# Moving the one-hot destination selection from the vector engine to the scalar engine in the edge loop, with a float32 destination table, a smaller feature ring and a retimed query schedule

A Trainium2 kernel in raw Bass, reviewed for correctness before it was run.

## The reference

~~~python
import numpy as np
import jax
import jax.numpy as jnp
def _softmax(x, axis=-1):
    return jax.nn.softmax(x, axis=axis)
def _gelu(x):
    return jax.nn.gelu(x, approximate=True)
def _silu(x):
    return jax.nn.silu(x)
def _sigmoid(x):
    return jax.nn.sigmoid(x)
def _layernorm(x, axis=-1, eps=1e-05):
    m = jnp.mean(x, axis=axis, keepdims=True)
    v = jnp.var(x, axis=axis, keepdims=True)
    return (x - m) / jnp.sqrt(v + eps)
def _scatter_add(tgt, idx, src, axis=0):
    return tgt.at[idx].add(src)
def _segment_sum(src, seg, n):
    return jax.ops.segment_sum(src, seg, n)
kernel_name = 'mk_gps_d1_gnn_r8_3eda02'
def setup_inputs(seed: int=0):
    np.random.seed(seed)
    _w = jnp.asarray
    def _rec_inputs():
        import jax
        import jax.numpy as jnp
        _gk = jax.random.key(seed)
        x = -0.0003713 + 1 * jax.random.normal(jax.random.fold_in(_gk, 1), (6250, 256), jnp.float32)
        src = jax.random.randint(jax.random.fold_in(_gk, 2), (200000,), 0, 6250, jnp.int32)
        dst = jax.random.randint(jax.random.fold_in(_gk, 3), (200000,), 0, 6250, jnp.int32)
        _o = jnp.argsort(dst, stable=True)
        src = src[_o]
        dst = dst[_o]
        return (x, src, dst)
    x, src, dst = _rec_inputs()
    def _L0_gnn_setup():
        import jax, jax.numpy as jnp
        import numpy as np
        N = 6250
        E = 100000
        H = 8
        C = 32
        HS = H * C
        NEG_SLOPE = 0.2
        EPS = 1e-16
        key = jax.random.key(seed)
        ks = jax.random.split(key, 6)
        x = jax.random.normal(ks[0], (N, HS), dtype=jnp.float32)
        edge_index = jax.random.randint(ks[1], (2, E), 0, N, dtype=jnp.int64)
        W = jax.random.normal(ks[2], (HS, HS), dtype=jnp.float32) * (1.0 / np.sqrt(HS))
        att_src = jax.random.normal(ks[3], (H, C), dtype=jnp.float32) * (1.0 / np.sqrt(C))
        att_dst = jax.random.normal(ks[4], (H, C), dtype=jnp.float32) * (1.0 / np.sqrt(C))
        bias = jax.random.normal(ks[5], (HS,), dtype=jnp.float32) * 0.02
        return {'x': x, 'edge_index': edge_index, 'W': W, 'att_src': att_src, 'att_dst': att_dst, 'bias': bias}
    _L0_gnn_all = _L0_gnn_setup()
    _L0_gnn_in = {k: v for k, v in _L0_gnn_all.items() if k in ('W', 'att_src', 'att_dst', 'bias')}
    del _L0_gnn_all
    def _L0_mix_setup():
        import jax, jax.numpy as jnp
        import numpy as np
        A, Bc, Cc = (0.5, 1.0, 1.0)
        H = 8
        EPS = 1e-12
        def _normalize(t):
            n = jnp.linalg.norm(t, axis=-1, keepdims=True)
            return t / jnp.maximum(n, EPS)
        key = jax.random.key(seed)
        ks = jax.random.split(key, 5)
        B, N, C = (8, 256, 256)
        D = C // H
        x = jax.random.normal(ks[0], (B, N, C), dtype=jnp.float32)
        Wqkv = jax.random.normal(ks[1], (3 * H * D, C), dtype=jnp.float32) * 0.02
        bqkv = jnp.zeros((3 * H * D,), dtype=jnp.float32)
        Wproj = jax.random.normal(ks[2], (C, H * D), dtype=jnp.float32) * 0.02
        bproj = jnp.zeros((C,), dtype=jnp.float32)
        temperature = jnp.ones((1, H, 1, 1), dtype=jnp.float32)
        return {'x': x, 'Wqkv': Wqkv, 'bqkv': bqkv, 'Wproj': Wproj, 'bproj': bproj, 'temperature': temperature}
    _L0_mix_all = _L0_mix_setup()
    _L0_mix_in = {k: v for k, v in _L0_mix_all.items() if k in ('Wqkv', 'bqkv', 'Wproj', 'bproj', 'temperature')}
    del _L0_mix_all
    def _L0_ffn_setup():
        import jax, jax.numpy as jnp
        import numpy as np
        B, S, H, F, E, K = (8, 512, 256, 512, 16, 2)
        EPS = 1e-05
        key = jax.random.key(seed)
        ks = jax.random.split(key, 9)
        sc = 0.02
        return {'x': jax.random.normal(ks[0], (B, S, H), dtype=jnp.float32), 'gate_w': jax.random.normal(ks[1], (H, E), dtype=jnp.float32) * sc, 'gate_b': jnp.zeros((E,), dtype=jnp.float32), 'w1': jax.random.normal(ks[2], (E, H, F), dtype=jnp.float32) * sc, 'b1': jnp.zeros((E, F), dtype=jnp.float32), 'w2': jax.random.normal(ks[3], (E, F, H), dtype=jnp.float32) * sc, 'b2': jnp.zeros((E, H), dtype=jnp.float32), 'gamma': jnp.ones((H,), dtype=jnp.float32), 'beta': jnp.zeros((H,), dtype=jnp.float32)}
    _L0_ffn_all = _L0_ffn_setup()
    _L0_ffn_in = {k: v for k, v in _L0_ffn_all.items() if k in ('gate_w', 'gate_b', 'w1', 'b1', 'w2', 'b2', 'gamma', 'beta')}
    del _L0_ffn_all
    return {'x': x, 'src': src, 'dst': dst, 'L0_gnn_W': _L0_gnn_in['W'], 'L0_gnn_att_src': _L0_gnn_in['att_src'], 'L0_gnn_att_dst': _L0_gnn_in['att_dst'], 'L0_gnn_bias': _L0_gnn_in['bias'], 'L0_mix_Wqkv': _L0_mix_in['Wqkv'], 'L0_mix_bqkv': _L0_mix_in['bqkv'], 'L0_mix_Wproj': _L0_mix_in['Wproj'], 'L0_mix_bproj': _L0_mix_in['bproj'], 'L0_mix_temperature': _L0_mix_in['temperature'], 'L0_ffn_gate_w': _L0_ffn_in['gate_w'], 'L0_ffn_gate_b': _L0_ffn_in['gate_b'], 'L0_ffn_w1': _L0_ffn_in['w1'], 'L0_ffn_b1': _L0_ffn_in['b1'], 'L0_ffn_w2': _L0_ffn_in['w2'], 'L0_ffn_b2': _L0_ffn_in['b2'], 'L0_ffn_gamma': _L0_ffn_in['gamma'], 'L0_ffn_beta': _L0_ffn_in['beta']}
def reference(x, src, dst, L0_gnn_W, L0_gnn_att_src, L0_gnn_att_dst, L0_gnn_bias, L0_mix_Wqkv, L0_mix_bqkv, L0_mix_Wproj, L0_mix_bproj, L0_mix_temperature, L0_ffn_gate_w, L0_ffn_gate_b, L0_ffn_w1, L0_ffn_b1, L0_ffn_w2, L0_ffn_b2, L0_ffn_gamma, L0_ffn_beta):
    import jax
    import jax.numpy as jnp
    def _L0_gnn_ref(x, edge_index, W, att_src, att_dst, bias):
        import jax, jax.numpy as jnp
        import numpy as np
        N = 6250
        E = 100000
        H = 8
        C = 32
        HS = H * C
        NEG_SLOPE = 0.2
        EPS = 1e-16
        src, dst = (edge_index[0], edge_index[1])
        xw = (x @ W).reshape(N, H, C)
        a_src = jnp.einsum('nhc,hc->nh', xw, att_src)
        a_dst = jnp.einsum('nhc,hc->nh', xw, att_dst)
        e = a_src[src] + a_dst[dst]
        e = jax.nn.leaky_relu(e, NEG_SLOPE)
        m = jax.ops.segment_max(e, dst, num_segments=N)
        m = jnp.where(jnp.isfinite(m), m, 0.0)
        ex = jnp.exp(e - m[dst])
        denom = jax.ops.segment_sum(ex, dst, num_segments=N)
        alpha = ex / (denom[dst] + EPS)
        msg = xw[src] * alpha[:, :, None]
        out = jax.ops.segment_sum(msg, dst, num_segments=N)
        out = out.reshape(N, HS) + bias
        return jax.nn.relu(out)
    def _L0_mix_ref(x, Wqkv, bqkv, Wproj, bproj, temperature):
        import jax, jax.numpy as jnp
        import numpy as np
        A, Bc, Cc = (0.5, 1.0, 1.0)
        H = 8
        EPS = 1e-12
        def _normalize(t):
            n = jnp.linalg.norm(t, axis=-1, keepdims=True)
            return t / jnp.maximum(n, EPS)
        B, N, C = x.shape
        D = C // H
        scale = float(D) ** 0.25
        qkv = (x @ Wqkv.T + bqkv).reshape(B, N, 3, H, D)
        qkv = jnp.transpose(qkv, (2, 0, 3, 1, 4))
        q, k, v = (qkv[0], qkv[1], qkv[2])
        q = q * scale
        v1 = jnp.concatenate([jnp.ones((B, H, N, 1), dtype=v.dtype), v], axis=-1)
        qn = _normalize(q) * (scale * temperature)
        kn = _normalize(k) * scale
        vN = v1 / N
        kv_mod = jnp.einsum('bhni,bhnj,bhne->bhije', kn, kn, vN)
        kv = jnp.einsum('bhnd,bhne->bhde', kn, vN)
        vsum = jnp.sum(vN, axis=-2)[:, :, None, :]
        y = A * jnp.einsum('bhni,bhnj,bhije->bhne', qn, qn, kv_mod) + scale ** 2 * Bc * jnp.einsum('bhnd,bhde->bhne', qn, kv) + scale ** 4 * Cc * vsum
        y_norm, y = (y[..., :1], y[..., 1:])
        y = y / y_norm
        out = jnp.transpose(y, (0, 2, 1, 3)).reshape(B, N, H * D)
        return out @ Wproj.T + bproj
    def _L0_ffn_ref(x, gate_w, gate_b, w1, b1, w2, b2, gamma, beta):
        import jax, jax.numpy as jnp
        import numpy as np
        B, S, H, F, E, K = (8, 512, 256, 512, 16, 2)
        EPS = 1e-05
        gate_logits = x @ gate_w + gate_b
        topk_vals, topk_idx = jax.lax.top_k(gate_logits, K)
        topk_w = jax.nn.softmax(topk_vals, axis=-1)
        h = jax.nn.relu(jnp.einsum('bsh,ehf->bsef', x, w1) + b1)
        expert_out = jnp.einsum('bsef,efh->bseh', h, w2) + b2
        sel = jnp.take_along_axis(expert_out, topk_idx[:, :, :, None], axis=2)
        moe = jnp.sum(topk_w[..., None] * sel, axis=2)
        y = x + moe
        mu = jnp.mean(y, axis=-1, keepdims=True)
        var = jnp.var(y, axis=-1, keepdims=True)
        return (y - mu) / jnp.sqrt(var + EPS) * gamma + beta
    edge_index = jnp.stack([src, dst])
    xn = _layernorm(x, axis=-1)
    x = x + _L0_gnn_ref(xn, edge_index, L0_gnn_W, L0_gnn_att_src, L0_gnn_att_dst, L0_gnn_bias) + _L0_mix_ref(xn[None], L0_mix_Wqkv, L0_mix_bqkv, L0_mix_Wproj, L0_mix_bproj, L0_mix_temperature)[0]
    x = x + _L0_ffn_ref(_layernorm(x, axis=-1)[None], L0_ffn_gate_w, L0_ffn_gate_b, L0_ffn_w1, L0_ffn_b1, L0_ffn_w2, L0_ffn_b2, L0_ffn_gamma, L0_ffn_beta)[0]
    return x
_drawn_inputs = setup_inputs
def setup_inputs(seed=0):
    import zlib
    import numpy as np
    out = dict(_drawn_inputs(seed))
    spreads = {'L0_mix_bqkv': (0.0, 0.1),
     'L0_mix_bproj': (0.0, 0.1),
     'L0_mix_temperature': (1.0, 0.6),
     'L0_ffn_gate_b': (0.0, 0.1),
     'L0_ffn_b1': (0.0, 0.714),
     'L0_ffn_b2': (0.0, 0.1),
     'L0_ffn_gamma': (1.0, 0.2),
     'L0_ffn_beta': (0.0, 0.1)}
    factors = {'L0_gnn_bias': 3.544, 'L0_mix_Wqkv': 22.76}
    for name, (base, spread) in spreads.items():
        noise = np.random.default_rng([zlib.crc32(name.encode()), seed]).standard_normal(out[name].shape)
        drawn = base * np.exp(spread * noise) if base else spread * noise
        out[name] = jnp.asarray(drawn.astype(out[name].dtype))
    for name, factor in factors.items():
        out[name] = (out[name] * factor).astype(out[name].dtype)
    return out
~~~

## The kernel before

This version passed the check below.

Parts that the change does not touch are left out, as marked.

~~~python
from contextlib import ExitStack
import concourse.bass as bass
from concourse import mybir
F32 = mybir.dt.float32
BF16 = mybir.dt.bfloat16
I32 = mybir.dt.int32
U32 = mybir.dt.uint32
ALU = mybir.AluOpType
ACT = mybir.ActivationFunctionType
AXX = mybir.AxisListType.X
RMAX = bass.bass_isa.ReduceOp.max
P = 128
N = 6250
E = 200000
D = 256
H = 8
C = D // H
T = 50
NFULL = N // P
NREST = N - NFULL * P
BLOCKS = -(-N // P)
TILES_PER_CHUNK = 4
CHUNK = TILES_PER_CHUNK * P
CHUNKS = 392
STEPS = CHUNKS + BLOCKS - 1
ROW = D + H
V1 = C + 1
DIAGS = C // 2 + 1
HALF = H // 2
FEAT = (DIAGS - 1) * C
FCH = FEAT // P
WRAP = C + DIAGS - 1
NEXP, FF = 16, 512
SLOT_ROWS = 2 * P
SLOT_TILES = (2 * N - NEXP) // SLOT_ROWS + NEXP
EXP_TILES = -(-N // SLOT_ROWS) + 1
SPARE = NEXP * EXP_TILES
WR = 4
YR = 8
assert SLOT_TILES % WR == 0
LN_EPS = 1e-5
NORM_EPS = 1e-12
TINY = 1e-37
A_COEF, B_COEF, C_COEF = 0.5, 1.0, 1.0
SCALE = float(C) ** 0.25
SLOPE = 0.2
PAD_DST = 1 << 20
R = 4
OCT = 8
GT4 = 4
GW = GT4 * P
GROUPS_Q = -(-T // GT4)
LIST_CHUNKS = 8
LIST_TILES = T - 2
SPAN = 4 * OCT
TQ = (GROUPS_Q + 1) * GT4
SCR = 3
FR = 8
PIECES = ("T0 T1 P000 P001 P002 P003 G0 P010 P011 P012 P013 G1 N0 P020 P021 P022 P023 N1 P030 P031 P032 P033 S0 P100 P101 P102 P103 "
          "P110 P111 P112 P113 P120 P121 P122 P123 P130 P131 P132 P133 S1 O0 O1").split()
assert STEPS % OCT == 0 and GROUPS_Q * SPAN + OCT < STEPS and OCT % R == 0
assert LIST_TILES % 2 == 0 and LIST_TILES * LIST_CHUNKS <= E // CHUNK and CHUNKS % (2 * R) == 0 and CHUNKS * CHUNK >= E and CHUNKS == OCT * (T - 1)
def wait(eng, sem, value):
    if isinstance(value, int) and value <= 0:
        return
    eng.wait_ge(sem, value)
def pairs(eng, count, body):
    body(0, 0)
    body(1, 1)
    with eng.Fori(1, count // 2) as i:
        body(i * 2, 0)
        body(i * 2 + 1, 1)
def ring(eng, count, slots, body):
    for j in range(slots):
        body(j, j)
    with eng.Fori(1, count // slots) as i:
# ... lines 77 to 95 left out
def bcast_rows(ap, n):
    return ap.unsqueeze(0).broadcast_to([P, n])
def gps_layer(nc, x, src, dst, gnn_W, att_src, att_dst, gnn_bias, Wqkv, bqkv, Wproj, bproj, temperature,
              gate_w, gate_b, w1, b1, w2, b2, gamma, beta, out):
    top = ExitStack()
    def sb(name, shape, dt=F32, ctx=None):
        return (ctx or top).enter_context(nc.sbuf_tensor(name, shape, dt))
    def ps(name, shape, ctx):
        return ctx.enter_context(nc.psum_tensor(name, shape, F32))
    def sem(name, ctx=None):
        return (ctx or top).enter_context(nc.semaphore(name))
    with top:
        node_rows = nc.dram_tensor("node_rows", (T * P, ROW), F32).ap()
        qn_dram = nc.dram_tensor("qn_dram", (TQ * P, D), F32).ap()
        src_lists = nc.dram_tensor("src_lists", (P, CHUNKS, TILES_PER_CHUNK), I32).ap()
        dst_pad = nc.dram_tensor("dst_pad", (CHUNKS, CHUNK), I32).ap()
        dst_bc = nc.dram_tensor("dst_bc", (4 * P, CHUNK), BF16).ap()
        slot_x = nc.dram_tensor("slot_x", ((SPARE + 1) * SLOT_ROWS, D), F32).ap()
        slot_y = nc.dram_tensor("slot_y", (SLOT_TILES * SLOT_ROWS, D), F32).ap()
        b1_cols = nc.dram_tensor("b1_cols", (NEXP, P, FF // P), F32).ap()
# ... lines 116 to 119 left out
        iota_neg = sb("iota_neg", [P, 1])
        ones = sb("ones", [P, P])
        valid = sb("valid", [P, T])
        iota_bf = sb("iota_bf", [P, P], BF16)
        adm_parts = sb("adm_parts", [P, T, 3, 2 * H], BF16)
        b_gnn = sb("b_gnn", [P, D])
        acc = sb("acc", [P, T, ROW])
        early = ExitStack()
        wp_t = sb("wp_t", [P, 2, D], ctx=early)
        b_proj = sb("b_proj", [P, D], ctx=early)
        mix_w = sb("mix_w", [P, FCH, H, C], ctx=early)
        w_far = sb("w_far", [P, 2, P], ctx=early)
        w_lin = sb("w_lin", [P, 2, P], ctx=early)
        w_gram = sb("w_gram", [P, 2, P], ctx=early)
        k_col = sb("k_col", [P, 2], ctx=early)
        v_col = sb("v_col", [P, 2], ctx=early)
        c_col = sb("c_col", [P, 1], ctx=early)
        sel_sum = sb("sel_sum", [P, FEAT], ctx=early)
        sel_far = sb("sel_far", [P, P], ctx=early)
        head_ones = sb("head_ones", [P, P], ctx=early)
        W_Q = D + 2 * H
        HT = FEAT // 2
        GK = HT + 1
        G4 = 4
        SP_ = G4 * P
        dst_t = sb("dst_t", [P, SP_, TILES_PER_CHUNK], BF16, ctx=early)
        tables = sb("tables", [2 * C + 1, SP_], I32, ctx=early)
        blk_row = tables[0:1, :]
        need_row = tables[C:C + 1, :]
        first_row = tables[2 * C:2 * C + 1, 0:CHUNKS]
        setup = ExitStack()
        adm = sb("adm", [P, T, 2 * H], ctx=setup)
        w_cat = sb("w_cat", [P, 2, 2 * D + 2 * D + 2 * H], ctx=setup)
        b_qkv = sb("b_qkv", [P, 3 * D], ctx=setup)
        ss_scale = sb("ss_scale", [P, 2 * H], ctx=setup)
        nrm_scale = sb("nrm_scale", [P, 2 * H], ctx=setup)
        mv = sb("mv", [P, T, 2], ctx=setup)
        rstd = sb("rstd", [P, T], ctx=setup)
        nmr = sb("nmr", [P, T], ctx=setup)
        a_s = sb("a_s", [P, T, H], ctx=setup)
        meet = sb("meet", [P, FCH + 1, C], ctx=setup)
        tg_sb = [sb(f"tg_sb{i}", [P, GK + P + 1], ctx=setup) for i in range(2)]
        with ExitStack() as c:
            raw = sb("raw", [P, 6, D], ctx=c)
# ... lines 164 to 210 left out
            def _(sp):
# ... lines 212 to 231 left out
                sp.dma_start(dst_pad[0:full, :], dst[0:full * CHUNK].rearrange("(a b) -> a b", b=CHUNK)).then_inc(scratch_out, 16)
                sp.dma_start(dst_pad[full:full + 1, 0:rest], dst[full * CHUNK:E].unsqueeze(0)).then_inc(scratch_out, 16)
                sp.dma_start(dst_pad[full:full + 1, rest:CHUNK], pad_i[0:1, 0:CHUNK - rest]).then_inc(scratch_out, 16)
                sp.dma_start(dst_pad[full + 1:CHUNKS, :], pad_i[0:CHUNKS - full - 1, :]).then_inc(scratch_out, 16)
                u4 = TILES_PER_CHUNK
                last = rest // u4
                sp.dma_start(src_lists[:, full:CHUNKS, :], pad_s[:, 0:(CHUNKS - full) * u4].rearrange("p (a u) -> p a u", u=u4)).then_inc(lists_padded, 16)
# ... lines 239 to 243 left out
                sp.dma_start(slot_x[SPARE * SLOT_ROWS:(SPARE + 1) * SLOT_ROWS, :].rearrange("(t p) f -> p t f", p=P),
                             zrow[:].unsqueeze(1).broadcast_to([P, SLOT_ROWS // P, D])).then_inc(scratch_out, 16)
                for t in range(T, TQ):
                    sp.dma_start(qn_dram[t * P:(t + 1) * P, :], zrow[:]).then_inc(scratch_out, 16)
# ... lines 248 to 252 left out
            def _(pool):
                pool.memset(ident[:], 0.0)
                pool.memset(ones[:], 1.0)
                pool.memset(valid[:], 1.0)
                pool.iota(iota_i[:], [[1, P]], base=0, channel_multiplier=0)
# ... lines 258 to 356 left out
        with ExitStack() as c:
# ... lines 358 to 382 left out
            KV_UNITS = 5
# ... lines 384 to 410 left out
            def _(act):
                def normalise(t, s):
                    act.activation(xn[s][:], resid[:, bass.ds(t, 1), :].rearrange("p a f -> p (a f)"), ACT.Identity,
                                   bias=nmr[:, bass.ds(t, 1)], scale=rstd[:, bass.ds(t, 1)]).then_inc(xn_ready, 1)
                def take_xt(t, s):
                    act.wait_ge(xt_in_psum, t + 1)
                    wait(act, projected, t - 1)
                    act.copy(xt[s][:], p_t[:, 0:D].rearrange("p (a b) -> p a b", a=2)).then_inc(xt_ready, 1)
                def body(t, s):
# ... lines 420 to 422 left out
                    act.copy(a_s[:, bass.ds(t, 1), :], p_row[:, D:D + H].unsqueeze(1))
                    act.copy(adm[:, bass.ds(t, 1), 0:H], p_row[:, ROW:ROW + H].unsqueeze(1)).then_inc(row_ready, 1)
                    act.wait_ge(qkv_taken, t + 1)
                    act.activation(sq[:], qk[s][:], ACT.Square).then_inc(squared, 1)
                    if not (isinstance(t, int) and t == T - 1):
                        take_xt(t + 1, 1 - s)
# ... lines 429 to 435 left out
                    act.activation(km[s][:].rearrange("p (h e) -> p h e", h=H), kk[s][:, :, 0:C], ACT.Copy,
                                   scale=mask[s][:]).then_inc(masked, 1)
                normalise(0, 0)
                normalise(1, 1)
# ... lines 440 to 448 left out
            def _(pe):
# ... lines 450 to 454 left out
                def turn(t, s):
# ... lines 456 to 458 left out
                    pe.transpose(p_t[:, P:D], xn[s][:, P:D], ident[:]).then_inc(xt_in_psum, 1)
                def sums(t, s):
                    pe.wait_ge(masked, t + 1)
                    pe.wait_ge(dve_feats, t + 1)
# ... lines 463 to 567 left out
            def _(pool):
                def body(t, s):
                    pool.wait_ge(k_ready, t + 1)
                    wait(pool, q_out[s], (t - s) * 8)
                    pool.tensor_tensor(qst[s][:].rearrange("p (h e) -> p h e", h=H), qk[s][:, 0:D].rearrange("p (h e) -> p h e", h=H),
                                       inv[s][:, 0:H].unsqueeze(2).broadcast_to([P, H, C]), ALU.mult).then_inc(q_ready, 1)
                    wait(pool, summed, t - 1)
                    for u in range(KV_UNITS, H):
# ... lines 576 to 582 left out
            def _(sp):
# ... lines 584 to 588 left out
                def with_lists(t, s):
                    body(t, s)
                    sp.dma_start(src_lists[:, bass.ts(t, LIST_CHUNKS), :],
                                 src[bass.ts(t, LIST_CHUNKS * CHUNK)].rearrange("(a p u) -> p a u", p=P, u=TILES_PER_CHUNK)).then_inc(lists_out, 16)
                pairs(sp, LIST_TILES, with_lists)
                for t in range(LIST_TILES, T):
# ... lines 595 to 599 left out
        with ExitStack() as c:
# ... lines 601 to 652 left out
            def _(dve):
# ... lines 654 to 691 left out
                for g in range(G4):
# ... lines 693 to 699 left out
                    dve.tensor_scalar(d_bf[g][:].rearrange("c (u p) -> c u p", u=TILES_PER_CHUNK),
                                      d_f[:].rearrange("c (p u) -> c u p", u=TILES_PER_CHUNK), -1.0, None, ALU.max).then_inc(rows_taken, 1)
                    dve.wait_ge(rows_turned, g + 1)
                    dve.tensor_scalar(dst_t[:, g * P:(g + 1) * P, :].rearrange("p s u -> p u s"), p_d[:].rearrange("p (u s) -> p u s", u=4),
                                      -1.0, None, ALU.max).then_inc(lists_ready, 1)
            @block.tensor
            def _(pe):
                pe.wait_ge(g_ready, 1)
                pe.matmul(p_g[:, 0:CHUNKS], ones[0:1, :], fdf[:], start=True, stop=True).then_inc(g_spread, 1)
                pe.wait_ge(b_ready, 1)
                for g in range(G4):
# ... lines 711 to 721 left out
        TC = TILES_PER_CHUNK
        with ExitStack() as c:
# ... lines 724 to 727 left out
            dst_all = [sb(f"dst_all{i}", [P, R, TC * P], BF16, ctx=c) for i in range(2)]
            sel = [sb(f"sel{i}", [P, TC, P], ctx=c) for i in range(R)]
            sel_t = [sb(f"sel_t{i}", [P, TC * P], BF16, ctx=c) for i in range(R)]
            lg = [sb(f"lg{i}", [P, TC, H], ctx=c) for i in range(2)]
            ends = [sb(f"ends{i}", [P, TC, 2 * H], ctx=c) for i in range(2)]
            qs = sb("qs", [P, GT4, D], ctx=c)
            q_t = [sb(f"q_t{i}", [P, GW], ctx=c) for i in range(2)]
            q_gram = [sb(f"q_gram{i}", [P, GW], ctx=c) for i in range(2)]
            r_norm = [sb(f"r_norm{i}", [P, GW], ctx=c) for i in range(2)]
            feat = [sb(f"qfeat{i}", [P, GW], ctx=c) for i in range(FR)]
            y_t = q_gram
            p_m = [ps(f"p_m{i}", [P, 512], c) for i in range(2)]
# ... lines 740 to 753 left out
            gathered = [sem(f"gathered{i}", c) for i in range(R)]
            sel_ready = sem("sel_ready", c)
            dst_in = [sem(f"dst_in{i}", c) for i in range(2)]
            sel_t_ready = sem("sel_t_ready", c)
# ... lines 758 to 760 left out
            msg_ready = sem("msg_ready", c)
            msg_summed = sem("msg_summed", c)
            acc_added = sem("acc_added", c)
            block = c.enter_context(nc.Block())
# ... lines 765 to 771 left out
            NA, ND, NF = len(by_act), len(by_dve), len(squared)
            def act_count(n, name):
                return n * NA + (by_act.index(name) + 1)
            def dve_count(n, name):
                return n * ND + (by_dve.index(name) + 1)
            def bank(name):
                return p_scr[PIECES.index(name) % SCR]
            def bank_free(pe, n, name):
                q = PIECES.index(name)
                same = [m for m in range(q % SCR, len(PIECES), SCR) if m < q]
                old, back = (PIECES[same[-1]], 0) if same else (PIECES[max(range(q % SCR, len(PIECES), SCR))], 1)
# ... lines 783 to 786 left out
            def slot(name):
                return squared.index(name) % FR
            def slot_free(act, n, name):
                f = squared.index(name)
                old, back = (f - FR, 0) if f >= FR else (max(range(f, NF, FR)), 1)
                wait(act, feat_used, (n - back) * NF + (old + 1))
            def p_e(j):
                return p_sp[j % 2][:, 0:TC * 3 * 2 * H]
            def chunk_in(ch, j):
                return (ch - j) * (16 * TC // R) + 16 * TC
            @block.gpsimd
            def _(pool):
                def last_use(ch):
                    return pool.value_load(first_row[0:1, bass.ds(ch - (R - 1), 1)], min_val=1, max_val=STEPS)
                def body(ch, q, j, done):
                    if done is not None:
# ... lines 803 to 805 left out
                    pool.sem_inc(gather_opened, 1)
                    for u in range(TC):
                        pool.indirect_dma_start(rows_g[:, j, u, :], None, node_rows,
                                                bass.IndirectOffsetOnAxis(ap=idx[q][:, j, u:u + 1], axis=0)).then_inc(gathered[j], 16)
# ... lines 810 to 820 left out
            def _(sp):
                def fetch(ch, q):
                    sp.dma_start(idx[q][:], src_lists[:, bass.ds(ch, R), :]).then_inc(idx_in[q], 16)
                def arrived(ch, j):
                    sp.wait_ge(gathered[j], chunk_in(ch, j))
# ... lines 826 to 836 left out
                    for q in range(2):
                        body(i * (2 * R) + q * R, q, True)
                for q in range(2):
                    body(CHUNKS - (2 - q) * R, q, False)
            @block.scalar
            def _(act):
                def load(n):
                    act.dma_start(qs[:], qn_dram[bass.ts(n, GW), :].rearrange("(t p) f -> p t f", p=P)).then_inc(q_in, 16)
                def load_dst(s, q):
                    act.dma_start(dst_all[q][:].rearrange("p s e -> p (s e)"),
                                  dst_bc[bass.ds(s, R), :].rearrange("(a s) e -> a (s e)", a=1).broadcast_to([P, R * TC * P])).then_inc(dst_in[q], 16)
                def select_turned(s, q, j):
                    if j == 0:
                        act.wait_ge(dst_in[q], (s - q * R) * (16 // R // 2) + 16)
                    act.activation(apart[j % 2][:], dst_all[q][:, j, :], ACT.Square, bias=iota_neg[:])
                    act.drain()
                    wait(act, dst_spread, s - R + 1)
                    act.activation(sel_t[j][:], apart[j % 2][:], ACT.Relu, bias=ones[:, 0:1], scale=-1.0).then_inc(sel_t_ready, 1)
                def take_queries(n, g):
                    act.wait_ge(act_filled, act_count(n, f"T{g}"))
                    act.copy(q_t[g][:], bank(f"T{g}")[:]).then_inc(act_freed, 1)
                def take_norm(n, g):
                    act.wait_ge(act_filled, act_count(n, f"N{g}"))
                    act.activation(r_norm[g][:], bank(f"N{g}")[:], ACT.Identity, bias=c_col[:]).then_inc(act_freed, 1)
                def square(n, name):
                    act.wait_ge(act_filled, act_count(n, name))
                    slot_free(act, n, name)
                    act.activation(feat[slot(name)][:], bank(name)[:], ACT.Square).then_inc(act_freed, 1)
                def square_pairs(n, g, m):
                    for h in range(HALF):
                        square(n, f"P{g}{m}{h}")
                def query(n, k):
                    if k in (0, 1):
                        take_queries(n, k)
                        if k == 1:
                            load(n + 1)
                    elif k in (2, 4, 9, 11):
                        square_pairs(n, 0, (2, 4, 9, 11).index(k))
                    elif k in (15, 17, 21, 22):
                        square_pairs(n, 1, (15, 17, 21, 22).index(k))
                    elif k in (7, 10):
                        take_norm(n, (7, 10).index(k))
                    elif k in (13, 25):
                        square(n, f"S{(13, 25).index(k)}")
                def body(s, k, n, last):
                    j = k % R
                    wait(act, msg_summed, s - 1)
                    act.wait_ge(logit_ready, s + 1)
                    act.activation(msg[j % 2][:, :, D:ROW], lg[j % 2][:], ACT.Exp).then_inc(weight_ready, 1)
                    select_turned(s + 3, (k + 3) // R % 2, (j + 3) % R)
                    if j == 1:
                        load_dst(s - 1 + 2 * R, k // R % 2)
                    if n is not None:
                        query(n, k)
                load(0)
                for q in range(2):
                    load_dst(q * R, q)
                for j in range(3):
                    select_turned(j, 0, j)
                rounds(act, body)
                for q in range(2):
                    act.wait_ge(dst_in[q], (STEPS // R // 2 + 1) * 16)
                act.wait_ge(q_in, (GROUPS_Q + 1) * 16)
            @block.vector
            def _(dve):
                def select(s, j):
                    wait(dve, msg_summed, s - R + 1)
                    d = dst_t[:, bass.ds(s, 1), :].rearrange("p s u -> p (s u)")
                    dve.tensor_tensor(sel[j][:], iota_bf[:].unsqueeze(1).broadcast_to([P, TC, P]),
                                      d.unsqueeze(2).broadcast_to([P, TC, P]), ALU.is_equal).then_inc(sel_ready, 1)
                def block_of(s):
                    return dve.value_load(blk_row[0:1, bass.ds(s, 1)], min_val=0, max_val=T - 1)
                def accumulate(s, j, b):
                    a = acc[:, bass.ds(b, 1), :].rearrange("p a f -> p (a f)")
                    dve.wait_ge(msg_summed, s + 1)
                    dve.tensor_tensor(a, a, p_m[j % 2][:, 0:ROW], ALU.add).then_inc(acc_added, 1)
                def add_mix(n, t2):
                    dve.wait_ge(dve_filled, dve_count(n, f"O{t2}"))
                    r = resid[:, bass.ds(n * GT4 + 2 * t2, 2), :]
                    dve.tensor_tensor(r, r, bank(f"O{t2}")[:].rearrange("p (t f) -> p t f", t=2), ALU.add).then_inc(dve_freed, 1)
                    dve.drain()
                    dve.tensor_tensor(r, r, b_proj[:].unsqueeze(1).broadcast_to([P, 2, D]), ALU.add)
                def times_gram(n, g):
                    dve.wait_ge(dve_filled, dve_count(n, f"G{g}"))
                    dve.scalar_tensor_tensor(out=q_gram[g][:], in0=bank(f"G{g}")[:], scalar=k_col[:, g:g + 1], in1=q_t[g][:],
                                             op0=ALU.add, op1=ALU.mult).then_inc(dve_freed, 1)
                def invert_norm(n, g):
                    dve.wait_ge(act_freed, act_count(n, f"N{g}"))
                    dve.reciprocal(r_norm[g][:], r_norm[g][:])
                def scale_y(n, g):
                    dve.wait_ge(y_summed, n * 2 + (g + 1))
                    dve.scalar_tensor_tensor(out=y_t[g][:], in0=p_y[:], scalar=v_col[:, g:g + 1], in1=r_norm[g][:],
                                             op0=ALU.add, op1=ALU.mult).then_inc(y_scaled, 1)
                def query(k, n, last):
                    if last is not None and (k == 0 or k == 1 and last < GROUPS_Q - 1):
                        add_mix(last, k)
                    if n is None:
                        return
                    if k in (4, 6):
                        times_gram(n, (4, 6).index(k))
                    elif k in (8, 11):
                        invert_norm(n, (8, 11).index(k))
                    elif k in (17, 28):
                        scale_y(n, (17, 28).index(k))
                def body(s, k, n, last):
                    j = k % R
                    if not (isinstance(s, int) and s < 2):
                        b = block_of(s - 2)
                    need = dve.value_load(need_row[0:1, bass.ds(s, 1)], min_val=1, max_val=CHUNKS)
                    slot = (need - 1) & (R - 1)
                    j1 = (j + 1) % R
                    select(s + 1, j1)
                    dve.wait_ge(dst_spread, s + 1)
                    dve.tensor_reduce(ends[j % 2][:], p_e(j).rearrange("p (u r a) -> p u a r", u=TC, r=3), AXX, ALU.add)
                    dve.drain()
                    dve.wait_ge(chunks_in, need)
                    g3 = rows_g[:, bass.ds(slot, 1), :, :].rearrange("p a u f -> p (a u) f")
                    pe3 = ends[j % 2]
                    l = lg[j % 2]
                    dve.tensor_tensor(l[:], g3[:, :, D:ROW], pe3[:, :, 0:H], ALU.add)
                    dve.drain()
                    dve.scalar_tensor_tensor(out=l[:], in0=l[:], scalar=SLOPE, in1=l[:], op0=ALU.mult, op1=ALU.max)
                    dve.drain()
                    dve.tensor_tensor(l[:], l[:], pe3[:, :, H:2 * H], ALU.subtract).then_inc(logit_ready, 1)
                    if not (isinstance(s, int) and s < 2):
                        accumulate(s - 2, j - 2, b)
                    query(k, n, last)
                    dve.wait_ge(weight_ready, s + 1)
                    m4 = msg[j % 2][:, :, 0:D].rearrange("p u (h e) -> p u h e", h=H)
                    dve.tensor_tensor(m4, g3[:, :, 0:D].rearrange("p u (h e) -> p u h e", h=H), msg[j % 2][:, :, D:ROW].unsqueeze(3).broadcast_to([P, TC, H, C]), ALU.mult).then_inc(msg_ready, 1)
                select(0, 0)
                rounds(dve, body)
                dve.wait_ge(dst_spread, STEPS + 2)
                for s in (STEPS - 2, STEPS - 1):
                    dve.drain()
                    accumulate(s, s % R, block_of(s))
                dve.drain()
            @block.tensor
            def _(pe):
                def block_of(s):
                    return pe.value_load(blk_row[0:1, bass.ds(s, 1)], min_val=0, max_val=T - 1)
                def spread(s, j, b):
                    wait(pe, logit_ready, s - 1)
                    pe.wait_ge(sel_t_ready, s + 1)
                    for u in range(TC):
                        mm = pe.matmul(p_e(j)[:, u * 6 * H:(u + 1) * 6 * H], sel_t[j][:, u * P:(u + 1) * P],
                                       adm_parts[:, bass.ds(b, 1), :, :].rearrange("p a r f -> p (a r f)"), start=True, stop=True)
                    mm.then_inc(dst_spread, 1)
                def aggregate(s, j):
                    wait(pe, acc_added, s - 1)
                    pe.wait_ge(msg_ready, s + 1)
                    pe.wait_ge(sel_ready, s + 1)
                    for u in range(TC):
                        mm = pe.matmul(p_m[j % 2][:, 0:ROW], sel[j][:, u, :], msg[j % 2][:, u, :], start=(u == 0), stop=(u == TC - 1))
                    mm.then_inc(msg_summed, 1)
                def turn_queries(n, g):
                    if g == 0:
# ... lines 994 to 1013 left out
                def sum_far(n, g):
                    bank_free(pe, n, f"S{g}")
                    pe.matmul(bank(f"S{g}")[:], sel_far[:], q_t[g][:], start=True, stop=True).then_inc(act_filled, 1)
                def weigh_rest(n, g):
                    pe.wait_ge(act_freed, act_count(n, f"S{g}"))
                    pe.matmul(p_y[:], w_far[:, g, :], feat[slot(f"S{g}")][:], start=False, stop=False, skip_group_check=True).then_inc(feat_used, 1)
                    pe.matmul(p_y[:], w_lin[:, g, :], q_t[g][:], start=False, stop=True, skip_group_check=True).then_inc(y_summed, 1)
                def gram(n, g):
                    pe.wait_ge(act_freed, act_count(n, f"T{g}"))
                    bank_free(pe, n, f"G{g}")
                    pe.matmul(bank(f"G{g}")[:], w_gram[:, g, :], q_t[g][:], start=True, stop=True).then_inc(dve_filled, 1)
                def norm(n, g):
                    pe.wait_ge(dve_freed, dve_count(n, f"G{g}"))
                    bank_free(pe, n, f"N{g}")
                    pe.matmul(bank(f"N{g}")[:], head_ones[:], q_gram[g][:], start=True, stop=True).then_inc(act_filled, 1)
                def project(n, t2):
                    pe.wait_ge(y_scaled, n * 2 + 2)
                    bank_free(pe, n, f"O{t2}")
                    for a in range(2):
                        for m in range(2):
                            t = 2 * t2 + a
                            mm = pe.matmul(bank(f"O{t2}")[:, a * D:(a + 1) * D], y_t[m][:, t * P:(t + 1) * P], wp_t[:, m, :], start=(m == 0), stop=(m == 1))
                    mm.then_inc(dve_filled, 1)
                def query(n, k):
                    pairs = {2: (0, 0), 4: (0, 1), 9: (0, 2), 11: (0, 3), 15: (1, 0), 17: (1, 1), 21: (1, 2), 22: (1, 3)}
                    sums = {6: (0, 0), 8: (0, 1), 12: (0, 2), 14: (0, 3), 18: (1, 0), 20: (1, 1), 24: (1, 2), 26: (1, 3)}
                    if k in (0, 1):
                        turn_queries(n, k)
                    elif k in pairs:
                        sum_pairs(n, *pairs[k])
                    elif k in sums:
                        weigh(n, *sums[k])
                    elif k in (3, 5):
                        gram(n, (3, 5).index(k))
                    elif k in (7, 10):
                        norm(n, (7, 10).index(k))
                    elif k in (13, 25):
                        sum_far(n, (13, 25).index(k))
                    elif k in (16, 27):
                        weigh_rest(n, (16, 27).index(k))
                    elif k in (30, 31):
                        project(n, k - 30)
                def body(s, k, n, last):
                    j = k % R
                    b = block_of(s + 2)
                    if not (isinstance(s, int) and s == 0):
                        aggregate(s - 1, (j - 1) % R)
                    if n is not None:
                        query(n, k)
                    spread(s + 2, (j + 2) % R, b)
                for j in range(2):
                    spread(j, j, block_of(j))
                rounds(pe, body)
                aggregate(STEPS - 1, (STEPS - 1) % R)
        early.close()
        late = ExitStack()
        PHASES, TP = 5, T // 5
        xl = acc[:, :, 0:D]
# ... lines 1072 to 1078 left out
        with ExitStack() as c:
# ... lines 1080 to 1138 left out
            PC = TP * NEXP
            GT = 5
            GROUPS = TP // GT
            AHEAD = 3
            @block.sync
            def _(sp):
# ... lines 1145 to 1149 left out
                for e in range(NEXP):
                    n = sp.value_load(offs_i[0:1, e:e + 1], min_val=e * EXP_TILES * SLOT_ROWS, max_val=e * EXP_TILES * SLOT_ROWS + N)
                    sp.dma_start(slot_x[bass.ds(n, SLOT_ROWS), :].rearrange("(p a) f -> p a f", p=P), zpad[:]).then_inc(padded, 16)
                sp.wait_ge(padded, NEXP * 16)
            @block.vector
            def _(dve):
                def scale(ph):
                    for g in range(ph * GROUPS, (ph + 1) * GROUPS):
                        a4 = acc[:, g * GT:(g + 1) * GT, 0:D].rearrange("p t (h e) -> p t h e", h=H)
                        dve.tensor_tensor(a4, a4, acc[:, g * GT:(g + 1) * GT, D:ROW].unsqueeze(3).broadcast_to([P, GT, H, C]), ALU.mult).then_inc(scaled, 1)
                def residual(ph):
                    for g in range(ph * GROUPS, (ph + 1) * GROUPS):
# ... lines 1162 to 1167 left out
                    if ph + AHEAD < PHASES:
                        scale(ph + AHEAD)
                    dve.drain()
                    span = slice(ph * TP, (ph + 1) * TP)
# ... lines 1172 to 1194 left out
                def choose(ph):
# ... lines 1196 to 1198 left out
                    dve.tensor_tensor(lgt[:, span, :], p_l[ph % 2][:, 0:PC].rearrange("p (t e) -> p t e", e=NEXP),
                                      gb[:].unsqueeze(1).broadcast_to([P, TP, NEXP]), ALU.add).then_inc(logits_taken, 1)
                    dve.drain()
                    for t in tiles:
# ... lines 1203 to 1214 left out
                    dve.drain()
                    dve.tensor_tensor(cnt[:], cnt[:], valid[:, span].unsqueeze(2).broadcast_to([P, TP, NEXP]), ALU.mult).then_inc(cnt_ready, 1)
                def place(ph):
                    span = slice(ph * TP, (ph + 1) * TP)
# ... lines 1219 to 1321 left out
            def _(pe):
# ... lines 1323 to 1340 left out
                def rank(ph):
# ... lines 1342 to 1345 left out
                    pe.matmul(p_r[ph % 2][:, 0:PC], tri[:], c2, start=True, stop=True)
                    pe.matmul(p_r[ph % 2][:, PC:2 * PC], ones[:], c2, start=True, stop=True).then_inc(ranked, 1)
                pe.wait_ge(w_in, 64)
                for u in range(T // 2):
# ... lines 1350 to 1362 left out
            def _(pool):
                pool.affine_select(out=tri[:], in_=ones[:], compare_op=ALU.is_ge, fill=0.0, base=-1,
                                   pattern=[[1, P]], channel_multiplier=-1).then_inc(tri_ready, 1)
                def bias(ph):
                    for g in range(ph * GROUPS, (ph + 1) * GROUPS):
                        a = acc[:, g * GT:(g + 1) * GT, 0:D]
                        pool.wait_ge(scaled, g + 1)
                        pool.tensor_tensor(a, a, b_gnn[:].unsqueeze(1).broadcast_to([P, GT, D]), ALU.add).then_inc(biased, 1)
                for ph in range(AHEAD):
                    bias(ph)
# ... lines 1373 to 1382 left out
        with ExitStack() as c:
            KF = FF // P
            HALVES = SLOT_ROWS // P
# ... lines 1386 to 1409 left out
            def _(sp):
                def body(t, s):
# ... lines 1412 to 1415 left out
                    wait(sp, y_ready, t - WR + 1)
                    sp.dma_start(wa[s][:], w1v[:, bass.ds(e, 1), :, :].rearrange("k a c f -> k (a c) f")).then_inc(w_in[s], 16)
                    sp.dma_start(ba[s][:], b1_cols[bass.ds(e, 1), :, :].rearrange("a p c -> p (a c)")).then_inc(w_in[s], 16)
                    sp.dma_start(wb[s][:], w2v[:, bass.ds(e, 1), :, :].rearrange("k a c f -> k (a c) f")).then_inc(w_in[s], 16)
                    sp.dma_start(bb[s][:], b2[bass.ds(e, 1), :].broadcast_to([P, D])).then_inc(w_in[s], 16)
                ring(sp, SLOT_TILES, WR, body)
            def w_loaded(t, s):
# ... lines 1423 to 1470 left out
            def _(dve):
# ... lines 1472 to 1475 left out
                def body(t, s):
# ... lines 1477 to 1481 left out
                    dve.tensor_tensor(ysb[s % 2][:], p_y[s % 2][:].rearrange("p (a f) -> p a f", a=HALVES),
                                      bb[s][:].unsqueeze(1).broadcast_to([P, HALVES, D]), ALU.add).then_inc(y_ready, 1)
                turned(0, 0)
                turned(1, 1)
# ... lines 1486 to 1568 left out
_INS = ['x', 'src', 'dst', 'L0_gnn_W', 'L0_gnn_att_src', 'L0_gnn_att_dst', 'L0_gnn_bias', 'L0_mix_Wqkv',
        'L0_mix_bqkv', 'L0_mix_Wproj', 'L0_mix_bproj', 'L0_mix_temperature', 'L0_ffn_gate_w', 'L0_ffn_gate_b',
        'L0_ffn_w1', 'L0_ffn_b1', 'L0_ffn_w2', 'L0_ffn_b2', 'L0_ffn_gamma', 'L0_ffn_beta']
_OUTS = [((N, D), 'float32')]
def kernel(**inputs):
# ... lines 1574 to 1579 left out
    for name in _INS:
        a = _np.ascontiguousarray(inputs[name])
        arrays[f"in_{name}_dram"] = a
        args.append(nc.dram_tensor(f"in_{name}_dram", a.shape, _mybir.dt.from_np(a.dtype), kind="ExternalInput").ap())
    for i, (shape, dtype) in enumerate(_OUTS):
        args.append(nc.dram_tensor(f"out_{i}_dram", shape, _mybir.dt.from_np(_np.dtype(dtype)), kind="ExternalOutput").ap())
# ... lines 1586 to 1589 left out
~~~

## The change

The edge loop's per-step `sel` matrix is built on the scalar engine as `Relu(1 - (dst - iota)^2)`, the form already used for `sel_t`, so the vector engine loses one wide `is_equal` per step. `dst_t` becomes float32 so that its columns can serve as the activation bias. The feature ring drops from 8 to 6 slots to pay for that space. The weigh steps of the query pipeline are pulled forward so that six slots suffice.

~~~diff
--- before.py
+++ after.py
@@ -54,9 +54,9 @@
 LIST_TILES = T - 2
 SPAN = 4 * OCT
 TQ = (GROUPS_Q + 1) * GT4
 SCR = 3
-FR = 8
+FR = 6
 PIECES = ("T0 T1 P000 P001 P002 P003 G0 P010 P011 P012 P013 G1 N0 P020 P021 P022 P023 N1 P030 P031 P032 P033 S0 P100 P101 P102 P103 "
           "P110 P111 P112 P113 P120 P121 P122 P123 P130 P131 P132 P133 S1 O0 O1").split()
 assert STEPS % OCT == 0 and GROUPS_Q * SPAN + OCT < STEPS and OCT % R == 0
 assert LIST_TILES % 2 == 0 and LIST_TILES * LIST_CHUNKS <= E // CHUNK and CHUNKS % (2 * R) == 0 and CHUNKS * CHUNK >= E and CHUNKS == OCT * (T - 1)
@@ -141,9 +141,9 @@
         HT = FEAT // 2
         GK = HT + 1
         G4 = 4
         SP_ = G4 * P
-        dst_t = sb("dst_t", [P, SP_, TILES_PER_CHUNK], BF16, ctx=early)
+        dst_t = sb("dst_t", [P, SP_, TILES_PER_CHUNK], ctx=early)
         tables = sb("tables", [2 * C + 1, SP_], I32, ctx=early)
         blk_row = tables[0:1, :]
         need_row = tables[C:C + 1, :]
         first_row = tables[2 * C:2 * C + 1, 0:CHUNKS]
@@ -851,8 +851,15 @@
                     act.activation(apart[j % 2][:], dst_all[q][:, j, :], ACT.Square, bias=iota_neg[:])
                     act.drain()
                     wait(act, dst_spread, s - R + 1)
                     act.activation(sel_t[j][:], apart[j % 2][:], ACT.Relu, bias=ones[:, 0:1], scale=-1.0).then_inc(sel_t_ready, 1)
+                def select(s, j):
+                    act.drain()
+                    for u in range(TC):
+                        act.activation(apart[j % 2][:, u * P:(u + 1) * P], iota_bf[:], ACT.Square, bias=dst_t[:, s, u:u + 1], scale=-1.0)
+                    act.drain()
+                    wait(act, msg_summed, s - R + 1)
+                    act.activation(sel[j][:].rearrange("p u n -> p (u n)"), apart[j % 2][:], ACT.Relu, bias=ones[:, 0:1], scale=-1.0).then_inc(sel_ready, 1)
                 def take_queries(n, g):
                     act.wait_ge(act_filled, act_count(n, f"T{g}"))
                     act.copy(q_t[g][:], bank(f"T{g}")[:]).then_inc(act_freed, 1)
                 def take_norm(n, g):
@@ -871,10 +878,10 @@
                         if k == 1:
                             load(n + 1)
                     elif k in (2, 4, 9, 11):
                         square_pairs(n, 0, (2, 4, 9, 11).index(k))
-                    elif k in (15, 17, 21, 22):
-                        square_pairs(n, 1, (15, 17, 21, 22).index(k))
+                    elif k in (15, 17, 21, 23):
+                        square_pairs(n, 1, (15, 17, 21, 23).index(k))
                     elif k in (7, 10):
                         take_norm(n, (7, 10).index(k))
                     elif k in (13, 25):
                         square(n, f"S{(13, 25).index(k)}")
@@ -883,8 +890,9 @@
                     wait(act, msg_summed, s - 1)
                     act.wait_ge(logit_ready, s + 1)
                     act.activation(msg[j % 2][:, :, D:ROW], lg[j % 2][:], ACT.Exp).then_inc(weight_ready, 1)
                     select_turned(s + 3, (k + 3) // R % 2, (j + 3) % R)
+                    select(s + 2, (j + 2) % R)
                     if j == 1:
                         load_dst(s - 1 + 2 * R, k // R % 2)
                     if n is not None:
                         query(n, k)
@@ -892,19 +900,16 @@
                 for q in range(2):
                     load_dst(q * R, q)
                 for j in range(3):
                     select_turned(j, 0, j)
+                for j in range(2):
+                    select(j, j)
                 rounds(act, body)
                 for q in range(2):
                     act.wait_ge(dst_in[q], (STEPS // R // 2 + 1) * 16)
                 act.wait_ge(q_in, (GROUPS_Q + 1) * 16)
             @block.vector
             def _(dve):
-                def select(s, j):
-                    wait(dve, msg_summed, s - R + 1)
-                    d = dst_t[:, bass.ds(s, 1), :].rearrange("p s u -> p (s u)")
-                    dve.tensor_tensor(sel[j][:], iota_bf[:].unsqueeze(1).broadcast_to([P, TC, P]),
-                                      d.unsqueeze(2).broadcast_to([P, TC, P]), ALU.is_equal).then_inc(sel_ready, 1)
                 def block_of(s):
                     return dve.value_load(blk_row[0:1, bass.ds(s, 1)], min_val=0, max_val=T - 1)
                 def accumulate(s, j, b):
                     a = acc[:, bass.ds(b, 1), :].rearrange("p a f -> p (a f)")
@@ -935,18 +940,16 @@
                     if k in (4, 6):
                         times_gram(n, (4, 6).index(k))
                     elif k in (8, 11):
                         invert_norm(n, (8, 11).index(k))
-                    elif k in (17, 28):
-                        scale_y(n, (17, 28).index(k))
+                    elif k in (15, 28):
+                        scale_y(n, (15, 28).index(k))
                 def body(s, k, n, last):
                     j = k % R
                     if not (isinstance(s, int) and s < 2):
                         b = block_of(s - 2)
                     need = dve.value_load(need_row[0:1, bass.ds(s, 1)], min_val=1, max_val=CHUNKS)
                     slot = (need - 1) & (R - 1)
-                    j1 = (j + 1) % R
-                    select(s + 1, j1)
                     dve.wait_ge(dst_spread, s + 1)
                     dve.tensor_reduce(ends[j % 2][:], p_e(j).rearrange("p (u r a) -> p u a r", u=TC, r=3), AXX, ALU.add)
                     dve.drain()
                     dve.wait_ge(chunks_in, need)
@@ -963,9 +966,8 @@
                     query(k, n, last)
                     dve.wait_ge(weight_ready, s + 1)
                     m4 = msg[j % 2][:, :, 0:D].rearrange("p u (h e) -> p u h e", h=H)
                     dve.tensor_tensor(m4, g3[:, :, 0:D].rearrange("p u (h e) -> p u h e", h=H), msg[j % 2][:, :, D:ROW].unsqueeze(3).broadcast_to([P, TC, H, C]), ALU.mult).then_inc(msg_ready, 1)
-                select(0, 0)
                 rounds(dve, body)
                 dve.wait_ge(dst_spread, STEPS + 2)
                 for s in (STEPS - 2, STEPS - 1):
                     dve.drain()
@@ -1034,24 +1036,24 @@
                             t = 2 * t2 + a
                             mm = pe.matmul(bank(f"O{t2}")[:, a * D:(a + 1) * D], y_t[m][:, t * P:(t + 1) * P], wp_t[:, m, :], start=(m == 0), stop=(m == 1))
                     mm.then_inc(dve_filled, 1)
                 def query(n, k):
-                    pairs = {2: (0, 0), 4: (0, 1), 9: (0, 2), 11: (0, 3), 15: (1, 0), 17: (1, 1), 21: (1, 2), 22: (1, 3)}
-                    sums = {6: (0, 0), 8: (0, 1), 12: (0, 2), 14: (0, 3), 18: (1, 0), 20: (1, 1), 24: (1, 2), 26: (1, 3)}
+                    pairs = {2: (0, 0), 4: (0, 1), 9: (0, 2), 11: (0, 3), 15: (1, 0), 17: (1, 1), 21: (1, 2), 23: (1, 3)}
+                    sums = {3: (0, 0), 6: (0, 1), 10: (0, 2), 12: (0, 3), 16: (1, 0), 18: (1, 1), 22: (1, 2), 24: (1, 3)}
                     if k in (0, 1):
                         turn_queries(n, k)
                     elif k in pairs:
                         sum_pairs(n, *pairs[k])
-                    elif k in sums:
+                    if k in sums:
                         weigh(n, *sums[k])
-                    elif k in (3, 5):
+                    if k in (3, 5):
                         gram(n, (3, 5).index(k))
                     elif k in (7, 10):
                         norm(n, (7, 10).index(k))
                     elif k in (13, 25):
                         sum_far(n, (13, 25).index(k))
-                    elif k in (16, 27):
-                        weigh_rest(n, (16, 27).index(k))
+                    elif k in (14, 27):
+                        weigh_rest(n, (14, 27).index(k))
                     elif k in (30, 31):
                         project(n, k - 30)
                 def body(s, k, n, last):
                     j = k % R
~~~

## The check

The check is the build for the chip, then a run in the instruction-level simulator with its race detector on. The run must end, and the outputs must be finite and agree with the reference within bounds. The ways it can end:

A. it passes
B. a data race: two accesses to the same memory (SBUF, PSUM or DRAM) that nothing orders, a PSUM bank conflict among them
C. a semaphore race: a wait that different increments can meet, or an increment or clear that is not ordered with a wait and can change what the wait sees
D. deadlock or hang: instructions wait on each other for ever, whether the build finds the cycle, the simulator stops, or the run times out
E. NaN or inf turns up in an output or on the way
F. wrong values: finite, but they differ from the reference by more than the check allows
G. a read of memory that was never written or still holds another tile's data, or an access out of bounds
H. the build refuses the kernel: no space, an operand or instruction that the hardware rules do not allow, or a check of the builder such as low-precision accumulation
I. the chip stops the program with an error

## The review, before the run

**`apart`, the least trusted place.** Two scratch buffers now serve two users on the scalar engine.
- At step s, `select_turned(s + 3, …, (j + 3) % R)` uses `apart[(j+1)%2]`. Then `select(s + 2, (j + 2) % R)` uses `apart[j%2]`.
- At step s+1 the turned selection uses `(j+4)%2`, which is `apart[j%2]` again. It is the buffer that the Relu of `select` has just been told to read.
- Between that Relu and the next `act.activation(apart[j % 2][:], dst_all[q][:, j, :], ACT.Square, …)` there are query work, two waits and the Exp. There is no `act.drain()`.
- The waits do not help. `msg_summed >= s` and `logit_ready >= s+2` imply `sel_ready` up to s+2 at most, while this Relu is increment s+3.
- The first case comes early: `select(1, 1)` reads `apart[1]`, and body 0 calls `select_turned(3, …, 3)`, which writes `apart[1]`.
- Before the change, strict alternation put a neighbour's drain between every read and the next write of the same buffer. `ends`, which only the vector engine uses, is doubled in the same way.
- The new drain at the head of `select` covers the prologue reuse of `apart[0]`, but `select_turned` has no such drain. If the race detector asks for completion between a read and a later write on one engine, this is a race. In-order streaming would keep the values right.

**`sel`.** The scalar engine writes `sel[(j+2)%4]` after `msg_summed >= s-1`, so `aggregate(s-2)`, its last reader, is done. The tensor engine waits `sel_ready >= s+1`. Two prologue selects plus one per step give 442 increments against a largest wait of 440. Safe.

**Tail.** `select` reaches rows 440 and 441. `dst_t` has 512 rows, all written by the four `g` passes in an earlier block.

**Values.** `(dst - iota)^2` is 0 on a match and at least 1 otherwise, including for the -1 clamp. The square of the padding is finite too. Relu gives exactly 0 or 1. Float32 holds the integers of `dst_t` exactly.

**Feature ring.** There are 34 squares per group of queries and 6 slots, and each square needs index f-6 weighed.
- P01x at k=4 needs P000 and P001, weighed at 3.
- P02x at 9 needs weighs from 3 and 6. P03x at 11 needs 6 and 10. S0 at 13 needs 10.
- P10x at 15 needs 10 and 12. P11x at 17 needs 12, S0's at 14, and 16.
- P12x at 21 needs 16 and 18. P13x at 23 needs 18 and 22. S1 at 25 needs 22.
- The wrap needs at most the weigh of S1 at 27.

Every weigh is issued at an earlier step, so there is no cycle.

**Query order.** P13 moves to 23 on both the scalar and tensor sides, and the fill order still matches `PIECES`. The split `if` chain lets k=3 run a weigh and a gram, and k=10 a weigh and a norm. `weigh_rest` at 14, `scale_y` at 15 and the next group's weigh at 16 follow `y_summed` and `y_scaled` order. `q_gram[0]` was last read by the norm at 7, which `invert_norm` at 8 already follows.

**Space.** `dst_t` grows from 4096 to 8192 bytes per partition. Two fewer `feat` tiles return 4096, so the edge phase is unchanged. Earlier phases gain 4 KiB each, and their local tiles are partly hidden.

**Build.** `dst_t[:, s, u:u + 1]` indexes with a loop value, while nearby code writes `bass.ds(s, 1)`. If plain indexing by a register is refused, the build stops. The [P, 1] float32 bias itself is fine, as `nmr` is used the same way.

Chances: A 0.34, B 0.43, C 0.01, D 0.03, E 0.01, F 0.02, G 0.02, H 0.13, I 0.01.

Forecast: B

## The result

The version failed with a data race.

~~~text
RaceCondition: Single-core race (core 0)
WRITE(apart1) without proper synchronization with prior op READ(apart1) which is Activation instruction #496, but this WRITE is only synchronized with Activation instructions through #495.
Prior Instruction I-11252 : ACT Activation out=[dt.float32@sel1_set:[[512, 128], [1, 512]]] in=[dt.bfloat16@apart1_set:[[512, 128], [1, 512]], dt.float32@ones_set:[[128, 128], [1, 1]], -1, 0] func=ActivationFunctionType.Relu  update:S[sel_ready]++1
Current Instruction I-11255 : ACT Activation out=[dt.bfloat16@apart1_set:[[512, 128], [1, 512]]] in=[dt.bfloat16@dst_all0_set+1536:[[2048, 128], [1, 512]], dt.float32@iota_neg_set:[[1, 128], [1, 1]], 1, 0] func=ActivationFunctionType.Square 
~~~

## The repair

A later version passed the same check. Against the failing version:

~~~diff
--- before.py
+++ after.py
@@ -842,29 +842,28 @@
             def _(act):
                 def load(n):
                     act.dma_start(qs[:], qn_dram[bass.ts(n, GW), :].rearrange("(t p) f -> p t f", p=P)).then_inc(q_in, 16)
                 def load_dst(s, q):
                     act.dma_start(dst_all[q][:].rearrange("p s e -> p (s e)"),
                                   dst_bc[bass.ds(s, R), :].rearrange("(a s) e -> a (s e)", a=1).broadcast_to([P, R * TC * P])).then_inc(dst_in[q], 16)
                 def select_turned(s, q, j):
                     if j == 0:
                         act.wait_ge(dst_in[q], (s - q * R) * (16 // R // 2) + 16)
-                    act.activation(apart[j % 2][:], dst_all[q][:, j, :], ACT.Square, bias=iota_neg[:])
+                    act.activation(apart[0][:], dst_all[q][:, j, :], ACT.Square, bias=iota_neg[:])
                     act.drain()
                     wait(act, dst_spread, s - R + 1)
-                    act.activation(sel_t[j][:], apart[j % 2][:], ACT.Relu, bias=ones[:, 0:1], scale=-1.0).then_inc(sel_t_ready, 1)
+                    act.activation(sel_t[j][:], apart[0][:], ACT.Relu, bias=ones[:, 0:1], scale=-1.0).then_inc(sel_t_ready, 1)
                 def select(s, j):
-                    act.drain()
                     for u in range(TC):
-                        act.activation(apart[j % 2][:, u * P:(u + 1) * P], iota_bf[:], ACT.Square, bias=dst_t[:, s, u:u + 1], scale=-1.0)
+                        act.activation(apart[1][:, u * P:(u + 1) * P], iota_bf[:], ACT.Square, bias=dst_t[:, s, u:u + 1], scale=-1.0)
                     act.drain()
                     wait(act, msg_summed, s - R + 1)
-                    act.activation(sel[j][:].rearrange("p u n -> p (u n)"), apart[j % 2][:], ACT.Relu, bias=ones[:, 0:1], scale=-1.0).then_inc(sel_ready, 1)
+                    act.activation(sel[j][:].rearrange("p u n -> p (u n)"), apart[1][:], ACT.Relu, bias=ones[:, 0:1], scale=-1.0).then_inc(sel_ready, 1)
                 def take_queries(n, g):
                     act.wait_ge(act_filled, act_count(n, f"T{g}"))
                     act.copy(q_t[g][:], bank(f"T{g}")[:]).then_inc(act_freed, 1)
                 def take_norm(n, g):
                     act.wait_ge(act_filled, act_count(n, f"N{g}"))
                     act.activation(r_norm[g][:], bank(f"N{g}")[:], ACT.Identity, bias=c_col[:]).then_inc(act_freed, 1)
                 def square(n, name):
                     act.wait_ge(act_filled, act_count(n, name))
                     slot_free(act, n, name)
@@ -895,20 +894,21 @@
                     if j == 1:
                         load_dst(s - 1 + 2 * R, k // R % 2)
                     if n is not None:
                         query(n, k)
                 load(0)
                 for q in range(2):
                     load_dst(q * R, q)
                 for j in range(3):
                     select_turned(j, 0, j)
-                for j in range(2):
-                    select(j, j)
+                    if j < 2:
+                        select(j, j)
+                act.drain()
                 rounds(act, body)
                 for q in range(2):
                     act.wait_ge(dst_in[q], (STEPS // R // 2 + 1) * 16)
                 act.wait_ge(q_in, (GROUPS_Q + 1) * 16)
             @block.vector
             def _(dve):
                 def block_of(s):
                     return dve.value_load(blk_row[0:1, bass.ds(s, 1)], min_val=0, max_val=T - 1)
                 def accumulate(s, j, b):
~~~

## Which parts matter

Each of these was run through the same check:

- only the part of the repair at lines 851 to 861 (from `act.activation(apart[j % 2][:], dst_all[q][:, j, :], ACT.Square, bias=`) of the failing version: failed with a data race, as before
- only the part of the repair at lines 904 to 905 (from `for j in range(2):`) of the failing version: failed with a data race, as before

## Why

**The fault.** The scalar engine has two scratch buffers, `apart[0]` and `apart[1]`, and two users of them after the change. `select_turned(s, q, j)` and `select(s, j)` both index with `apart[j % 2]`. Each fills the buffer with Square, drains, and reads it with Relu.

Before the change only `select_turned` used the pair, with strict alternation. The drain in the middle of one call separated the other buffer's Relu read from the next Square write to it.

In `body`, `select_turned(s + 3, …, (j + 3) % R)` takes parity j+1. Then `select(s + 2, (j + 2) % R)` takes parity j. One step later `select_turned` takes parity j+4, which is j again. So every step writes the buffer that the last Relu of the previous step reads. No `act.drain()` lies between them.

**The message.** The reported read goes to `sel1`, and the reported write comes from `dst_all0_set+1536`, which is j = 3 (3 × 512). The first such pair is `select(1, 1)` at the end of the prologue, then `select_turned(3, 0, 3)` in step 0.

The instruction numbers fit, if each call is one instruction. I-11252 is the Relu. The wait on `msg_summed` is skipped at s = 0, so the `logit_ready` wait and the Exp are the two that follow. I-11255 is the Square.

The last drain stands just before the Relu, so it covers Activation instructions through #495 but not #496. The wait `logit_ready >= 1` proves nothing about #496. Step 0's logits depend on `dst_spread` and `chunks_in`, not on `sel_ready`.

**The repair.** Lines 851 to 861 give `select_turned` only `apart[0]` and `select` only `apart[1]`. In the loop the two calls alternate, so each call's inner drain stands between the other user's Relu and its next Square. The ordering is real; the check is not merely silenced.

These lines alone still failed with a data race. Counting explains it: the prologue would run `select_turned(0)`, `(1)` and `(2)` back to back on `apart[0]`, so the second Square follows the first Relu with no drain.

Lines 904 to 905 interleave `select(j, j)` into that prologue and add `act.drain()` before `rounds`. By the same count, that drain separates the Relu of `select_turned(2)` from the first Square on `apart[0]` in step 0.

The prologue part alone also failed. With the old indexing, `select(2, 2)` in step 0 reads `apart[0]`, and `select_turned(4, …, 0)` in step 1 writes it undrained. Both parts are therefore needed in this repair.

With both parts in place, the drain at the head of `select` is no longer needed. `FR = 6`, the float32 `dst_t`, the query timetable and `dst_t[:, s, u:u + 1]` stay as they were in the passing version, so they play no part.

An `act.drain()` at the head of `select_turned` should also order the accesses in the failing version (not run).

**Not settled.** Which pairs the two partial runs reported is not shown, nor is a run without only the drain before `rounds`. `rounds` is left out above, so its first step being s = 0 is inferred.

## On a chip

Harm on a chip is doubtful and nothing shown settles it. The Trainium skill's page "PSUM — Partial Sum Buffer" calls ScalarE's queue strict FIFO, and "ScalarE: Activation LUTs" measures back-to-back ACTIVATEs overlapping by about 93 ns. Here an Exp stands between the Relu's read and the Square's write, so the write very probably trails the read, but no page measures a write after a read on this engine.

## The review in hindsight

The review was right, and it named the exact pair the tool reported: "`select(1, 1)` reads `apart[1]`, and body 0 calls `select_turned(3, …, 3)`, which writes `apart[1]`." The deciding step was to work out the parity of both users over two consecutive steps. It then asked what stands between the Relu and the next Square, and found "There is no `act.drain()`."

It also closed the way out through semaphores by counting. The waits imply `sel_ready` only up to s+2, while the Relu in question is increment s+3.

It explained why the old code was clean, with the neighbour's drain falling between read and rewrite. It saw that the drain at the head of `select` has no counterpart in `select_turned`.

Its main rival suspicion, that `dst_t[:, s, u:u + 1]` might be refused by the build, was unfounded. The failing version reached the simulator with that line, and the passing version keeps it. The feature ring, the `sel` counts and the query order, all judged safe, stand unchanged in the version that passed.

## What to carry to other kernels

When a second user is added to an alternating pair of scratch buffers, write out the buffer index of every call over two trips and the prologue. For each write, find a drain after the last read, or a wait that proves that this read has finished; here the `logit_ready` wait stood between them and proved nothing. The race detector asked for that here although reader and writer were on the same engine.

A drain before a read does not cover that read. An arrangement that relies on a neighbour's drain holds only while consecutive calls use different buffers, so a prologue that runs one user several times in a row needs checking separately.
